# A change to a kernel

A Trainium2 kernel in Tile. Each change is traced through the code before it is run; then its result is given, and at the end why.

## The inputs

The reference program's inputs, by name, type and shape:

~~~text
L0_attn_a_x: float32 [2, 2048, 512]
L0_attn_a_W_rvk: float32 [1536, 512]
L0_attn_a_W_out: float32 [512, 512]
L0_attn_a_time_decay: float32 [512]
L0_attn_a_time_first: float32 [512]
L0_attn_b_in_proj_w: float32 [2048, 512]
L0_attn_b_conv_w: float32 [1024, 1, 4]
L0_attn_b_conv_b: float32 [1024]
L0_attn_b_x_proj_w: float32 [160, 1024]
L0_attn_b_dt_proj_w: float32 [1024, 128]
L0_attn_b_dt_proj_b: float32 [1024]
L0_attn_b_A_log: float32 [1024, 16]
L0_attn_b_D_param: float32 [1024]
L0_attn_b_out_proj_w: float32 [512, 1024]
L0_ffn_lut: float32 [16]
L0_ffn_gate_idx: int32 [1376, 512]
L0_ffn_up_idx: int32 [1376, 512]
L0_ffn_down_idx: int32 [512, 1376]
~~~

## The kernel

This version passes the check below.

~~~python
from contextlib import ExitStack
import concourse.bass as bass
import concourse.tile as tile
from concourse import mybir
from concourse.masks import make_identity
from concourse._compat import with_exitstack
F32 = mybir.dt.float32
I32 = mybir.dt.int32
AF = mybir.ActivationFunctionType
ALU = mybir.AluOpType
PSUM = bass.MemoryType.PSUM
DRAM = bass.MemoryType.DRAM
P = 128
NTOK = 4096
SEQ = 2048
C = 512
KC = C // P
FF = 1376
NF = (FF + P - 1) // P
NLUT = 16
DI = 1024
ND = DI // P
NS = 16
RK = 128
KCONV = 4
EPS = 1e-5
TA = 512
TB = 256
SLOTS = 32
NQ = NS // 4
TINY = 1e27
HUGE = 1e30
def rows(i):
    return min(P, FF - i * P)
class Line:
    def __init__(self):
        self.items = []
    def at(self, t, fn, *args):
        self.items.append((t, len(self.items), fn, args))
    def emit(self):
        for _, _, fn, args in sorted(self.items, key=lambda item: item[:2]):
            fn(*args)
@with_exitstack
def block_kernel(ctx: ExitStack, tc: tile.TileContext, a: dict, out: bass.AP):
    nc = tc.nc
    V, S, G, PE = nc.vector, nc.scalar, nc.gpsimd, nc.tensor
    const = ctx.enter_context(tc.tile_pool(name="const", bufs=1))
    dram = ctx.enter_context(tc.tile_pool(name="dram", bufs=1, space=DRAM))
    ident = const.tile([P, P], F32, name="ident")
    make_identity(nc, ident)
    mhalf = const.tile([P, 4], F32, name="mhalf")
    G.memset(mhalf, -0.5)
    lut = const.tile([P, NLUT], F32, name="lut")
    nc.sync.dma_start(lut, a["lut"].partition_broadcast(P))
    wff = [dram.tile([P, 3 * C], F32, name=f"wff{i}") for i in range(NF)]
    x1d = [dram.tile([TA, C], F32, name=f"x1d{i}") for i in range(NTOK // TA)]
    with ExitStack() as pa:
        wpool = pa.enter_context(tc.tile_pool(name="a_w", bufs=1))
        xp = pa.enter_context(tc.tile_pool(name="a_x", bufs=2))
        xnp = pa.enter_context(tc.tile_pool(name="a_xn", bufs=2))
        small = pa.enter_context(tc.tile_pool(name="a_small", bufs=2))
        carp = pa.enter_context(tc.tile_pool(name="a_car", bufs=2))
        wk = pa.enter_context(tc.tile_pool(name="a_wk", bufs=11))
        lp = pa.enter_context(tc.tile_pool(name="a_lut", bufs=1))
        mmp = pa.enter_context(tc.tile_pool(name="a_mm", bufs=5, space=PSUM))
        lkp = pa.enter_context(tc.tile_pool(name="a_lk", bufs=3, space=PSUM))
        wcol = wpool.tile([P, KC], F32, name="wcol")
        ucol = wpool.tile([P, KC], F32, name="ucol")
        nc.sync.dma_start(wcol, a["time_decay"])
        nc.sync.dma_start(ucol, a["time_first"])
        S.activation(wcol, wcol, AF.Exp)
        V.tensor_scalar(wcol, wcol, -1.0, None, ALU.mult)
        wu = wpool.tile([P, KC], F32, name="wu")
        nwu = wpool.tile([P, KC], F32, name="nwu")
        V.tensor_tensor(wu, wcol, ucol, ALU.add)
        V.tensor_scalar(nwu, wu, -1.0, None, ALU.mult)
        wrvk = wpool.tile([P, KC, 3 * C], F32, name="wrvk")
        wout = wpool.tile([P, KC, C], F32, name="wout")
        first = xp.tile([P, TA // P, C], F32, tag="x", name="x")
        nc.sync.dma_start(first, a["x"][:TA, :].rearrange("(j p) c -> p j c", p=P))
        for k in range(KC):
            nc.sync.dma_start(wrvk[:, k, :], a["w_rvk"][k * P : (k + 1) * P, :])
        nc.sync.dma_start(wout, a["w_out"].rearrange("(k p) d -> p k d", p=P))
        poly = wpool.tile([P, NLUT], I32, name="poly")
        V.tensor_copy(poly, lut.bitcast(I32))
        for k in range(4):
            half = poly.rearrange("p (a t b) -> p a t b", t=2, b=1 << k)
            V.tensor_tensor(half[:, :, 1, :], half[:, :, 1, :], half[:, :, 0, :], ALU.bitwise_xor)
        AA = dict(k=-1.258, r=-0.633, v=-0.836, head=-1.029, sig=-0.383, top=-0.977, e1=-0.75,
                  e2=-0.62, state=-0.495, vb=-0.271, car=-0.075, num=0.253, den=0.229, rec=0.247,
                  y=0.413, x=-3.46, stats=-3.029, stat=0.083, each=0.062, copy=0.119, fmul=0.867,
                  opened=-3.355, mean=-2.71, scale=-2.177, turn=-2.106, out=3.964, outs=0.02,
                  add=0.188, bits=(-3.02, 29.13), marks=(-4.09, 10.75), ahead=0.503, ff=(11.44,
                  31.66), ffln=10.705, fgate=0.559, fdown=2.36, times=0.284)
        NBITS = 8
        line = Line()
        def run(steps):
            next(steps, None)
        def spread(t, n):
            return [t[0] + (t[1] - t[0]) * (i + 0.5) / n for i in range(n)]
        def lookup(i):
            def it(name, bufs=1):
                return lp.tile([P, 3 * C], I32, tag=name, name=name, bufs=bufs)
            ix = it("m3")
            nc.sync.dma_start(ix, a["idx"][i])
            yield
            m = []
            for k in range(4):
                m.append(ix if k == 3 else it(f"m{k}"))
                V.tensor_scalar(m[k], ix, 31 - k, 31, ALU.logical_shift_left,
                                ALU.arith_shift_right)
                yield
            m01 = it("m01")
            V.tensor_tensor(m01, m[0], m[1], ALU.bitwise_and)
            yield
            t = it("t", 2)
            for hi in (3, 2, 1, 0):
                c = [poly[:, 4 * hi + n : 4 * hi + n + 1] for n in range(4)]
                to = t if hi == 3 else it("g")
                V.tensor_scalar(to, m[0], c[1], c[0], ALU.bitwise_and, ALU.bitwise_xor)
                yield
                V.scalar_tensor_tensor(to, m[1], c[2], to, ALU.bitwise_and, ALU.bitwise_xor)
                yield
                V.scalar_tensor_tensor(to, m01, c[3], to, ALU.bitwise_and, ALU.bitwise_xor)
                yield
                if hi == 1:
                    V.tensor_tensor(to, to, m[2], ALU.bitwise_and)
                    yield
                if hi < 3:
                    V.tensor_tensor(t, t, to, ALU.bitwise_xor)
                    yield
                if hi > 1:
                    V.tensor_tensor(t, t, m[5 - hi], ALU.bitwise_and)
                    yield
            nc.sync.dma_start(wff[i], t.bitcast(F32))
        BF16 = mybir.dt.bfloat16
        rest = wpool.tile([P, NLUT], F32, name="rest")
        wide = wpool.tile([P, NLUT], F32, name="wide")
        V.tensor_copy(rest, lut)
        pieces = wpool.tile([P, 3, NLUT, P], BF16, name="pieces")
        for q in range(3):
            piece = wpool.tile([P, NLUT], BF16, name=f"piece{q}")
            V.tensor_copy(piece, rest)
            V.tensor_copy(wide, piece)
            V.tensor_tensor(rest, rest, wide, ALU.subtract)
            for j in range(NLUT):
                S.activation(pieces[:, q, j, :], ident, AF.Copy, scale=wide[:, j : j + 1])
        def lookup_pe(i, times):
            box = {}
            def load():
                ix = lp.tile([P, 3 * C], I32, tag="ix", name="ix", bufs=2)
                nc.sync.dma_start(ix, a["idx"][i])
                box["ix"] = ix
            def cast():
                box["ixb"] = lp.tile([P, 3 * C], BF16, tag="ixb", name="ixb", bufs=1)
                S.copy(box["ixb"], box["ix"])
            def mark(j):
                box[j] = lp.tile([P, 3 * C], BF16, tag="one", name="one", bufs=3)
                V.tensor_scalar(box[j], box["ixb"], float(j), None, ALU.is_equal)
            def add(j):
                if j == 0:
                    box["w"] = [lkp.tile([P, C], F32, tag="lk", name="lk") for _ in range(3)]
                for q in range(3):
                    for b in range(3):
                        PE.matmul(box["w"][b], lhsT=pieces[:, q, j, :], rhs=box[j][:, b * C : (b + 1) * C],
                                  start=(j == 0 and q == 0), stop=(j == NLUT - 1 and q == 2))
            def take():
                t = lp.tile([P, 3 * C], I32, tag="t", name="t", bufs=2)
                for b in range(3):
                    S.copy(t.bitcast(F32)[:, b * C : (b + 1) * C], box["w"][b])
                nc.sync.dma_start(wff[i], t.bitcast(F32))
            line.at(times[0] - 1.0, load)
            line.at(times[0] - AA["ahead"] - 0.03, cast)
            for j in range(NLUT):
                line.at(times[j] - AA["ahead"], mark, j)
                line.at(times[j], add, j)
            line.at(times[-1] + 0.03, take)
        def layernorm(t, n, rows_of, box):
            def stats(j):
                if j == 0:
                    box["st"] = small.tile([P, n, 6], F32, tag=f"st{n}", name="st")
                    box["mv"] = small.tile([P, n, 2], F32, tag=f"mv{n}", name="mv")
                V.bn_stats(box["st"][:, j, :], rows_of(j))
                V.bn_aggr(box["mv"][:, j, :], box["st"][:, j, :])
            def mean():
                mv = box["mv"]
                rs = box["rs"] = small.tile([P, n, 1], F32, tag=f"rs{n}", name="rs")
                nm = box["nm"] = small.tile([P, n, 1], F32, tag=f"nm{n}", name="nm")
                G.tensor_scalar(rs, mv[:, :, 1:2], EPS, None, ALU.add)
                G.tensor_tensor(rs[:, :, 0], rs[:, :, 0], mhalf[:, :n], ALU.pow)
                G.tensor_tensor(nm, rs, mv[:, :, 0:1], ALU.mult)
                G.tensor_scalar(nm, nm, -1.0, None, ALU.mult)
            def scale(j):
                box["xn", j] = xnp.tile([P, C], F32, tag="xn", name="xn")
                S.activation(box["xn", j], rows_of(j), AF.Identity, bias=box["nm"][:, j, :],
                             scale=box["rs"][:, j, :])
            def turn(j):
                tr = box["tr", j] = mmp.tile([P, KC, P], F32, tag="mm", name="tr")
                for k in range(KC):
                    PE.transpose(tr[:, k, :], box["xn", j][:, k * P : (k + 1) * P], ident)
            def copy(j):
                S.copy(box["xnT"][:, :, j * P : (j + 1) * P], box["tr", j])
            line.at(t + AA["mean"], mean)
            for j in range(n):
                d = AA["each"] * j
                line.at(t + AA["stats"] + AA["stat"] * j, stats, j)
                line.at(t + AA["scale"] + d, scale, j)
                line.at(t + AA["turn"] + d, turn, j)
                line.at(t + AA["turn"] + d + AA["copy"], copy, j)
        def feed_forward(order, times):
            nj = TB // P
            x1 = x1d[0][:TB, :].rearrange("(j p) c -> p j c", p=P)
            box, ws, gus, hs = {}, {}, {}, {}
            def load():
                box["x"] = lp.tile([P, nj, C], F32, tag="fx", name="fx")
                nc.sync.dma_start(box["x"], x1)
                box["xnT"] = lp.tile([P, KC, TB], F32, tag="fT", name="fT")
            def fetch(n):
                w = lp.tile([P, 3 * C], I32, tag="ix", name="w", bufs=2).bitcast(F32)
                nc.sync.dma_start(w, wff[order[n]])
                ws[n] = w
            def gate(n):
                m = rows(order[n])
                if n == 0:
                    box["po"] = [lkp.tile([P, C], F32, tag="lk", name="po") for _ in range(nj)]
                gus[n] = lkp.tile([P, 2, TB], F32, tag="lk", name="gu")
                for d in range(2):
                    wd = ws[n][:, d * C : (d + 1) * C].rearrange("p (k f) -> p k f", k=KC)
                    for k in range(KC):
                        PE.matmul(gus[n][:m, d, :], lhsT=wd[:, k, :m], rhs=box["xnT"][:, k, :],
                                  start=(k == 0), stop=(k == KC - 1))
            def unit(n):
                m = rows(order[n])
                h = hs[n] = lp.tile([P, TB], F32, tag="fh", name="fh", bufs=2)
                S.activation(h[:m], gus[n][:m, 0, :], AF.Silu)
            def mul(n):
                m = rows(order[n])
                V.tensor_tensor(hs[n][:m], hs[n][:m], gus[n][:m, 1, :], ALU.mult)
            def down(n):
                m = rows(order[n])
                for j in range(nj):
                    PE.matmul(box["po"][j], lhsT=hs[n][:m, j * P : (j + 1) * P],
                              rhs=ws[n][:m, 2 * C :], start=(n == 0), stop=(n == NF - 1))
            def close():
                for j in range(nj):
                    V.tensor_tensor(box["x"][:, j, :], box["x"][:, j, :], box["po"][j], ALU.add)
                nc.sync.dma_start(x1, box["x"])
            line.at(AA["ffln"] + AA["stats"] - 0.5, load)
            layernorm(AA["ffln"], nj, lambda j: box["x"][:, j, :], box)
            for n, t in enumerate(times):
                line.at(t - 0.8, fetch, n)
                line.at(t, gate, n)
                line.at(t + AA["fgate"], unit, n)
                line.at(t + AA["fmul"], mul, n)
                line.at(t + AA["fdown"], down, n)
            line.at(times[-1] + AA["fdown"] + 0.1, close)
        def chunk(ci, t):
            box = {"nxt": {}}
            cars[ci] = box
            def load():
                box["x"] = xp.tile([P, TA // P, C], F32, tag="x", name="x")
                nc.sync.dma_start(
                    box["x"], a["x"][ci * TA : (ci + 1) * TA, :].rearrange("(j p) c -> p j c", p=P)
                )
            def open_():
                box["xnT"] = xp.tile([P, KC, TA], F32, tag="xnT", name="xnT")
            def out_(j):
                po = box["po", j] = mmp.tile([P, C], F32, tag="mm", name="po")
                for k in range(KC):
                    PE.matmul(po, lhsT=box["yT"][:, k, j * P : (j + 1) * P], rhs=wout[:, k, :],
                              start=(k == 0), stop=(k == KC - 1))
            def add(j):
                V.tensor_tensor(box["x"][:, j, :], box["x"][:, j, :], box["po", j], ALU.add)
                if j == TA // P - 1:
                    nc.sync.dma_start(x1d[ci].rearrange("(j p) c -> p j c", p=P), box["x"])
            if ci:
                line.at(t + AA["x"], load)
            else:
                box["x"] = first
            line.at(t + AA["opened"], open_)
            layernorm(t, TA // P, lambda j: box["x"][:, j, :], box)
            for c in range(KC):
                block(ci, c, t + c, box)
            for j in range(TA // P):
                line.at(t + AA["out"] + AA["outs"] * j, out_, j)
                line.at(t + AA["out"] + AA["outs"] * j + AA["add"], add, j)
        def block(ci, c, t, chunk):
            old, new = slice(0, TA), slice(1, TA + 1)
            w1 = wcol[:, c : c + 1]
            box = {}
            def proj(which):
                ps = box[which] = mmp.tile([P, TA], F32, tag="mm", name="ps")
                lo = which * C + c * P
                for k in range(KC):
                    PE.matmul(ps, lhsT=wrvk[:, k, lo : lo + P], rhs=chunk["xnT"][:, k, :],
                              start=(k == 0), stop=(k == KC - 1))
            def tile_(name):
                box[name] = wk.tile([P, TA], F32, tag="wk", name=name)
                return box[name]
            def sig():
                S.activation(tile_("sig"), box[0], AF.Sigmoid)
            def head():
                st3 = box["st3"] = wk.tile([P, 3, TA + 1], F32, tag="opq", name="opq", bufs=2)
                box["o"], box["p"], box["q"] = (st3[:, d, :] for d in range(3))
                if ci % (SEQ // TA) == 0:
                    V.memset(st3[:, 0, 0:1], -1e38)
                    V.memset(st3[:, 1:3, 0], 0.0)
                else:
                    S.copy(st3[:, :, 0], cars[ci - 1]["nxt"][:, :, c])
            def top():
                o = box["o"]
                V.tensor_tensor_scan(o[:, new], w1.to_broadcast([P, TA]), box[2], o[:, 0:1],
                                     ALU.add, ALU.max)
                V.scalar_tensor_tensor(tile_("e"), o[:, old], w1, box[2], ALU.add, ALU.subtract)
            def weights():
                a2 = box["a2"] = mmp.tile([P, TA], F32, tag="mm", name="a2")
                b2, e = tile_("b2"), box["e"]
                S.activation(b2, e, AF.Relu)
                S.activation(b2, b2, AF.Exp, scale=-1.0)
                S.activation(a2, e, AF.Relu, scale=-1.0)
                S.activation(a2, a2, AF.Exp, scale=-1.0)
            def weights_y():
                bb, aa, e = tile_("bb"), tile_("aa"), box["e"]
                S.activation(bb, e, AF.Relu, bias=nwu[:, c : c + 1])
                S.activation(bb, bb, AF.Exp, scale=-1.0)
                S.activation(aa, e, AF.Relu, bias=wu[:, c : c + 1], scale=-1.0)
                S.activation(aa, aa, AF.Exp, scale=-1.0)
            def state():
                bv, p, q = tile_("bv"), box["p"], box["q"]
                V.tensor_tensor(bv, box["b2"], box[1], ALU.mult)
                V.tensor_tensor_scan(p[:, new], box["a2"], bv, p[:, 0:1], ALU.mult, ALU.add)
                V.tensor_tensor_scan(q[:, new], box["a2"], box["b2"], q[:, 0:1], ALU.mult, ALU.add)
            def vb():
                V.tensor_tensor(tile_("vb"), box["bb"], box[1], ALU.mult)
            def car():
                if c == 0:
                    chunk["nxt"] = carp.tile([P, 3, KC], F32, tag="car", name="car")
                S.copy(chunk["nxt"][:, :, c], box["st3"][:, :, TA])
            def den():
                d = tile_("d")
                G.tensor_tensor(d, box["aa"], box["q"][:, old], ALU.mult)
                G.tensor_tensor(d, d, box["bb"], ALU.add)
            def num():
                aa, vb = box["aa"], box["vb"]
                G.tensor_tensor(aa, aa, box["p"][:, old], ALU.mult)
                G.tensor_tensor(vb, aa, vb, ALU.add)
                G.tensor_tensor(vb, vb, box["sig"], ALU.mult)
            def rec():
                r, d2 = tile_("rec"), mmp.tile([P, TA], F32, tag="mm", name="d2")
                S.activation(r, box["d"], AF.Ln)
                S.copy(d2, box["d"])
                S.activation(r, r, AF.Exp, scale=-1.0)
                box["d2"] = d2
            def times_rec():
                G.tensor_tensor(box["vb"], box["vb"], box["rec"], ALU.mult)
            def y():
                if c == 0:
                    chunk["yT"] = xp.tile([P, KC, TA], F32, tag="yT", name="yT", bufs=1)
                d2 = box["d2"]
                V.scalar_tensor_tensor(d2, d2, -1.0, box["rec"], ALU.mult, ALU.mult)
                V.scalar_tensor_tensor(chunk["yT"][:, c, :], d2, 2.0, box["vb"], ALU.add, ALU.mult)
            for name, which in (("k", 2), ("r", 0), ("v", 1)):
                line.at(t + AA[name], proj, which)
            for name, fn in (("head", head), ("sig", sig), ("top", top), ("e1", weights), ("e2", weights_y),
                             ("state", state), ("vb", vb), ("car", car), ("num", num), ("den", den),
                             ("rec", rec), ("times", times_rec), ("y", y)):
                line.at(t + AA[name], fn)
        cars = {}
        for ci in range(NTOK // TA):
            chunk(ci, KC * ci)
        npe = NF - NBITS
        done = []
        pt = spread(AA["marks"], npe * NLUT)
        for i in range(npe):
            lookup_pe(i, pt[NLUT * i : NLUT * (i + 1)])
            done.append((pt[NLUT * (i + 1) - 1], i))
        NSTEP = 23
        bt = spread(AA["bits"], NBITS * NSTEP)
        for i in range(NBITS):
            steps, ts = lookup(npe + i), bt[NSTEP * i : NSTEP * (i + 1)]
            line.at(ts[0] - (0.35 if i == 0 else 8.5 * (bt[1] - bt[0])), run, steps)
            for t in ts + [ts[-1] + 0.001]:
                line.at(t, run, steps)
            done.append((ts[-1], npe + i))
        feed_forward([i for _, i in sorted(done)], spread(AA["ff"], NF))
        with tc.manual_schedule():
            line.emit()
    with ExitStack() as pb:
        NWS, LEAD = 18, 8.0
        wpool = pb.enter_context(tc.tile_pool(name="b_w", bufs=1))
        xp = pb.enter_context(tc.tile_pool(name="b_x", bufs=8))
        wsp = pb.enter_context(tc.tile_pool(name="b_ws", bufs=NWS))
        tp = pb.enter_context(tc.tile_pool(name="b_T", bufs=4))
        hp = pb.enter_context(tc.tile_pool(name="b_h", bufs=7))
        up = pb.enter_context(tc.tile_pool(name="b_u", bufs=2))
        dp = pb.enter_context(tc.tile_pool(name="b_d", bufs=2))
        dbp = pb.enter_context(tc.tile_pool(name="b_db", bufs=6))
        accp = pb.enter_context(tc.tile_pool(name="b_acc", bufs=6))
        bcp = pb.enter_context(tc.tile_pool(name="b_bc", bufs=2))
        sgp = pb.enter_context(tc.tile_pool(name="b_sg", bufs=3))
        wk = pb.enter_context(tc.tile_pool(name="b_wk", bufs=2))
        small = pb.enter_context(tc.tile_pool(name="b_small", bufs=2))
        bcd_p = pb.enter_context(tc.tile_pool(name="b_bcd", bufs=2, space=DRAM))
        mmp = pb.enter_context(tc.tile_pool(name="b_mm", bufs=5, space=PSUM))
        dap = pb.enter_context(tc.tile_pool(name="b_dA", bufs=3, space=PSUM))
        cw = wpool.tile([P, ND, KCONV], F32, name="cw")
        cb = wpool.tile([P, ND], F32, name="cb")
        dtb = wpool.tile([P, ND], F32, name="dtb")
        dcol = wpool.tile([P, ND], F32, name="dcol")
        acol = wpool.tile([P, ND, NS], F32, name="acol")
        for tl, nm in ((cw, "conv_w"), (cb, "conv_b"), (dtb, "dt_b"), (dcol, "D"), (acol, "A_log")):
            nc.sync.dma_start(tl, a[nm])
        S.activation(acol, acol, AF.Exp)
        V.tensor_scalar(acol, acol, -1.0, -1.0 / TINY, ALU.mult, ALU.min)
        hst = wpool.tile([P, ND, NS], F32, name="hst")
        h0 = wpool.tile([P, ND, NS], F32, name="h0")
        G.memset(hst, 0.0)
        cst = wpool.tile([P, ND, KCONV - 1], F32, name="cst")
        wxp = wpool.tile([P, ND, RK + 2 * NS], F32, name="wxp")
        wdt = wpool.tile([P, DI], F32, name="wdt")
        nc.sync.dma_start(wxp, a["x_proj"].rearrange("(k p) d -> p k d", p=P))
        nc.sync.dma_start(wdt, a["dt_proj"])
        nchunk = NTOK // TB
        NJ = TB // P
        AT = dict(total=0.13, y=1.08, decay=1.1, grow=1.5, fold=2.75, gates=(2.59, 0.82, 24.96,
                  26.99), front=(6.05, 6.48, 7.41, 8.16), f2=(8.75, 8.93, 12.67, 14.17, 14.38,
                  16.88), f1=(21.88, 21.98, 24.35, 24.27, 29.8, 25.63), f2d=16.39, f1d=30.14,
                  x=11.42, step0=20.87, step1=9.48, step=2.56, exp=0.62, log=1.16, fix=2.12,
                  du=3.52, carry=3.52, zero=4.38, proj=2.49, frontln=3.04, f2ln=5.92, f1ln=18.95,
                  store=29.71, taps=1.03, conv=0.04, unit=1.86, add=0.6, silu=-0.29, hT=0.36,
                  scale=0.19, turn=0.82, g1ln=-5.01, g1=0.94, g1s=1.17, late=7.66, step1a=-5.72,
                  ahead=12.53, spread=2.01, gsilu=0.64)
        line = Line()
        xs = {}
        def mm(name="ps"):
            return mmp.tile([P, 2, TB], F32, tag="mm", name=name)
        class Stream:
            def __init__(self):
                self.wanted = []
            def piece(self, first, last, src):
                box = {}
                self.wanted.append((first, len(self.wanted), last, src, box))
                return box
            def lay(self):
                self.wanted.sort(key=lambda p: p[:2])
                free = []
                for n, (first, _, last, src, box) in enumerate(self.wanted):
                    t = first - LEAD
                    if n >= NWS:
                        t = max(t, max(free[: n - NWS + 1]) + 0.001)
                    assert t < first, (n, t, first)
                    free.append(last)
                    line.at(t, self.load, src, box)
            def load(self, src, box):
                box["w"] = wsp.tile([P, C], F32, tag="w", name="w")
                nc.sync.dma_start(box["w"], src)
        stream = Stream()
        def load_x(ci):
            xs[ci] = []
            for j in range(NJ):
                x1 = xp.tile([P, C], F32, tag="x", name="x")
                r = (ci * TB + j * P) % TA
                nc.sync.dma_start(x1, x1d[(ci * TB + j * P) // TA][r : r + P, :])
                xs[ci].append(x1)
        def store_x(ci):
            for j in range(NJ):
                r = ci * TB + j * P
                nc.sync.dma_start(out[r : r + P, :], xs[ci][j])
            del xs[ci]
        def ln(t, ci, box):
            def stats():
                box["xnT"] = tp.tile([P, KC, TB], F32, tag="xnT", name="xnT")
                st = small.tile([P, NJ, 6], F32, tag="st", name="st")
                mv = small.tile([P, NJ, 2], F32, tag="mv", name="mv")
                rs = small.tile([P, NJ, 1], F32, tag="rs", name="rs")
                for j in range(NJ):
                    V.bn_stats(st[:, j, :], xs[ci][j])
                    V.bn_aggr(mv[:, j, :], st[:, j, :])
                G.tensor_scalar(rs, mv[:, :, 1:2], EPS, None, ALU.add)
                G.tensor_tensor(rs[:, :, 0], rs[:, :, 0], mhalf[:, :NJ], ALU.pow)
                nrs = small.tile([P, NJ, 1], F32, tag="nrs", name="nrs")
                G.tensor_scalar(nrs, rs, -1.0, None, ALU.mult)
                box["mv"], box["rs"], box["nrs"] = mv, rs, nrs
            def scale(j):
                box["xn", j] = wk.tile([P, C], F32, tag="xn", name="xn")
                nm = small.tile([P, 1], F32, tag=f"nm{j}", name="nm")
                S.activation(nm, box["mv"][:, j, 0:1], AF.Copy, scale=box["nrs"][:, j, :])
                S.activation(box["xn", j], xs[ci][j], AF.Identity, bias=nm, scale=box["rs"][:, j, :])
            def turn(j):
                tr = mmp.tile([P, KC, P], F32, tag="mm", name="tr")
                for k in range(KC):
                    PE.transpose(tr[:, k, :], box["xn", j][:, k * P : (k + 1) * P], ident)
                S.copy(box["xnT"][:, :, j * P : (j + 1) * P], tr)
            line.at(t, stats)
            for j in range(NJ):
                line.at(t + AT["scale"] + 0.1 * j, scale, j)
                line.at(t + AT["turn"] + 0.1 * j, turn, j)
        def residual(times, ci, lhsT, src):
            po, n = [], len(times)
            w = [stream.piece(t, t + 0.01, src(i)) for i, t in enumerate(times)]
            def first():
                for j in range(NJ):
                    po.append(mmp.tile([P, C], F32, tag="mm", name="po"))
            def one(i):
                lw = lhsT(i)
                m = lw.shape[0]
                for j in range(NJ):
                    PE.matmul(po[j], lhsT=lw[:, j * P : (j + 1) * P], rhs=w[i]["w"][:m],
                              start=(i == 0), stop=(i == n - 1))
            def add(j):
                V.tensor_tensor(xs[ci][j], xs[ci][j], po[j], ALU.add)
            line.at(times[0], first)
            for i, t in enumerate(times):
                line.at(t + 0.005, one, i)
            for j in range(NJ):
                line.at(times[-1] + 0.3 + AT["add"] + 0.15 * j, add, j)
        def feed_forward(t_ln, times, td, dtd, ci):
            box, hT, ps = {}, {}, {}
            ln(t_ln, ci, box)
            def product(w, m, to):
                w = w["w"].rearrange("p (k f) -> p k f", k=KC)
                for k in range(KC):
                    PE.matmul(to[:m], lhsT=w[:, k, :m], rhs=box["xnT"][:, k, :],
                              start=(k == 0), stop=(k == KC - 1))
            def half(i, j, w):
                if i + 1 < NF:
                    ps[i, j] = mm("pgu"[j : j + 2])
                    for n in range(2):
                        product(w[n], P, ps[i, j][:, n, :])
                else:
                    if j == 0:
                        ps[i, 0] = ps[i, 1] = mm()
                    product(w[0], rows(i), ps[i, j][:, j, :])
            def gate(i):
                h = hp.tile([P, 2, TB], F32, tag="hT", name="hT")
                hT[i], hT[i + 1] = h[: rows(i), 0, :], h[:, 1, :]
                if i + 1 < NF:
                    S.activation(h, ps[i, 0], AF.Silu)
                else:
                    m = rows(i)
                    S.activation(h[:m, 0, :], ps[i, 0][:m, 0, :], AF.Silu)
                ps[i, "h"] = h
            def close(i):
                h = ps[i, "h"]
                if i + 1 < NF:
                    V.tensor_tensor(h, h, ps[i, 1], ALU.mult)
                else:
                    m = rows(i)
                    V.tensor_tensor(h[:m, 0, :], h[:m, 0, :], ps[i, 0][:m, 1, :], ALU.mult)
            for i, ti in zip(range(0, NF, 2), times):
                d = 0.65 if i + 1 < NF else 0.3
                for j in range(2):
                    tj = ti + d * j
                    w = [stream.piece(tj, tj + 0.01, wff[i + n][:, j * C : (j + 1) * C])
                         for n in range(min(2, NF - i))]
                    line.at(tj + 0.005, half, i, j, w)
                line.at(ti + d + AT["silu"], gate, i)
                line.at(ti + 2 * d + AT["hT"], close, i)
            residual([td + dtd * i for i in range(NF)], ci, lambda i: hT[i], lambda i: wff[i][:, 2 * C :])
        def front(t_ln, times, tx, ci, box):
            ln(t_ln, ci, box)
            xin, ps = {}, {}
            def product(cp, w):
                ps[cp] = mm()
                for j in range(2):
                    wj = w[j]["w"].rearrange("p (k f) -> p k f", k=KC)
                    for k in range(KC):
                        PE.matmul(ps[cp][:, j, :], lhsT=wj[:, k, :], rhs=box["xnT"][:, k, :],
                                  start=(k == 0), stop=(k == KC - 1))
            def copy(cp):
                two = slice(2 * cp, 2 * cp + 2)
                x = xin[cp] = wk.tile([P, 2, TB + KCONV - 1], F32, tag="xin", name="xin")
                if ci % (SEQ // TB) == 0:
                    G.memset(x[:, :, : KCONV - 1], 0.0)
                else:
                    S.copy(x[:, :, : KCONV - 1], cst[:, two, :])
                S.copy(x[:, :, KCONV - 1 :], ps[cp])
                S.copy(cst[:, two, :], x[:, :, TB:])
                for j in range(2):
                    c = 2 * cp + j
                    S.activation(ps[cp][:, j, :], ps[cp][:, j, :], AF.Identity,
                                 bias=cb[:, c : c + 1], scale=cw[:, c, KCONV - 1 : KCONV])
            def taps(cp, j):
                c = 2 * cp + j
                for i in range(KCONV - 1):
                    V.scalar_tensor_tensor(ps[cp][:, j, :], xin[cp][:, j, i : i + TB],
                                           cw[:, c, i : i + 1], ps[cp][:, j, :], ALU.mult, ALU.add)
            def unit(cp):
                if cp == 0:
                    box["u"] = up.tile([P, ND, TB], F32, tag="u", name="u")
                S.activation(box["u"][:, 2 * cp : 2 * cp + 2, :], ps[cp], AF.Silu)
            for cp, tp_ in enumerate(times):
                w = [stream.piece(tp_, tp_ + 0.01, a["in_proj"][2 * cp + j]) for j in range(2)]
                line.at(tp_ + 0.005, product, cp, w)
                line.at(tp_ + AT["conv"], copy, cp)
                for j in range(2):
                    line.at(tp_ + AT["taps"] + 0.35 * j, taps, cp, j)
                line.at(tp_ + AT["unit"], unit, cp)
            def x_product():
                p2 = mm()
                for j, (lo, m) in enumerate(((0, RK), (RK, 2 * NS))):
                    for c in range(ND):
                        PE.matmul(p2[:m, j, :], lhsT=wxp[:, c, lo : lo + m], rhs=box["u"][:, c, :],
                                  start=(c == 0), stop=(c == ND - 1))
                bcs = wk.tile([2 * NS, TB], F32, tag="bcs", name="bcs", bufs=1)
                S.copy(bcs, p2[: 2 * NS, 1, :])
                box["dtl"] = wk.tile([P, TB], F32, tag="dtl", name="dtl")
                S.copy(box["dtl"], p2[:, 0, :])
                box["bcd"] = bcd_p.tile([2 * NS, TB], F32, tag="bcd", name="bcd")
                nc.sync.dma_start(box["bcd"], bcs)
            line.at(tx, x_product)
        def step_size(t, box, half):
            ps, w1, lt = {}, {}, {}
            def product(q):
                if q == 0:
                    box["dl", half] = dp.tile([P, 4, TB], F32, tag="dl", name="dl")
                    box["du", half] = dp.tile([P, 4, TB], F32, tag="du", name="du")
                dl = box["dl", half]
                ps[q] = mm()
                for j in range(2):
                    c = 4 * half + 2 * q + j
                    PE.matmul(ps[q][:, j, :], lhsT=wdt[:, c * P : (c + 1) * P], rhs=box["dtl"],
                              start=True, stop=True)
                for j in range(2):
                    c = 4 * half + 2 * q + j
                    S.activation(dl[:, 2 * q + j, :], ps[q][:, j, :], AF.Relu, bias=dtb[:, c : c + 1])
                    S.activation(ps[q][:, j, :], ps[q][:, j, :], AF.Abs, bias=dtb[:, c : c + 1])
            def grow(q):
                S.activation(ps[q], ps[q], AF.Exp, scale=-1.0)
                w1[q] = wk.tile([P, 2, TB], F32, tag="w1", name="w1")
                S.activation(w1[q], ps[q], AF.Identity, bias=1.0)
            def log(q):
                lt[q] = wk.tile([P, 2, TB], F32, tag="lt", name="lt")
                S.activation(lt[q], w1[q], AF.Ln)
            def correct(q):
                V.scalar_tensor_tensor(ps[q], w1[q], 1.0, ps[q], ALU.subtract, ALU.subtract)
                V.tensor_tensor(lt[q], lt[q], ps[q], ALU.subtract)
            def close(q):
                two = slice(2 * q, 2 * q + 2)
                dl, du = box["dl", half], box["du", half]
                G.tensor_tensor(dl[:, two, :], dl[:, two, :], lt[q], ALU.add)
                G.tensor_tensor(du[:, two, :], dl[:, two, :],
                                box["u"][:, 4 * half + 2 * q : 4 * half + 2 * q + 2, :], ALU.mult)
            def carry(q):
                for j in range(2):
                    c = 4 * half + 2 * q + j
                    S.activation(h0[:, c, :], acol[:, c, :], AF.Exp,
                                 scale=box["dl", half][:, 2 * q + j, 0:1])
            def cut(q):
                c = 4 * half + 2 * q
                G.tensor_tensor(h0[:, c : c + 2, :], h0[:, c : c + 2, :], hst[:, c : c + 2, :], ALU.mult)
                G.memset(box["dl", half][:, 2 * q : 2 * q + 2, 0:1], HUGE)
            for q in range(2):
                tq = t + AT["step"] * q
                line.at(tq, product, q)
                line.at(tq + AT["exp"], grow, q)
                line.at(tq + AT["log"], log, q)
                line.at(tq + AT["fix"], correct, q)
                line.at(tq + AT["du"], close, q)
                line.at(tq + AT["carry"], carry, q)
                line.at(tq + AT["zero"], cut, q)
        def scan(t, gates, ci, box):
            y, sg, bs, cs, db, wi, acc = {}, {}, {}, {}, {}, {}, {}
            def load(half, q):
                for w, to in ((0, bs), (1, cs)):
                    b = to[half, q] = bcp.tile([P, 4, TB], F32, tag=f"bc{w}", name=f"bc{w}")
                    r = w * NS + 4 * q
                    nc.sync.dma_start(b, box["bcd"][r : r + 4, :].partition_broadcast(P))
            def gate(cp, w):
                ps = mm()
                for j in range(2):
                    wj = w[j]["w"].rearrange("p (k f) -> p k f", k=KC)
                    for k in range(KC):
                        PE.matmul(ps[:, j, :], lhsT=wj[:, k, :], rhs=box["xnT"][:, k, :],
                                  start=(k == 0), stop=(k == KC - 1))
                wi[cp] = ps
            def unit(cp):
                sg[cp] = sgp.tile([P, 2, TB], F32, tag="sg", name="sg")
                S.activation(sg[cp], wi[cp], AF.Silu)
            def grow(half, q, c4):
                d = db[half, q, c4] = dbp.tile([P, 4, TB], F32, tag="db", name="db")
                G.tensor_tensor(d, box["du", half][:, c4, :].unsqueeze(1).to_broadcast([P, 4, TB]),
                                bs[half, q], ALU.mult)
                if ci % (SEQ // TB):
                    G.tensor_tensor(d[:, :, 0], d[:, :, 0],
                                    h0[:, 4 * half + c4, 4 * q : 4 * q + 4], ALU.add)
            def decay(half, q, c4, m):
                h = db[half, q, c4, m] = dap.tile([P, 2, TB], F32, tag="dA", name="h")
                for n in range(2):
                    col = 4 * q + 2 * m + n
                    S.activation(h[:, n, :], box["dl", half][:, c4, :], AF.Exp,
                                 scale=acol[:, 4 * half + c4, col : col + 1])
            def run(half, q, c4, m):
                h, d = db[half, q, c4, m], db[half, q, c4]
                two = slice(2 * m, 2 * m + 2)
                def flat(x):
                    return x.rearrange("p n t -> p (n t)")
                V.tensor_tensor_scan(flat(h), flat(h), flat(d[:, two, :]), 0.0, ALU.mult, ALU.add)
                V.tensor_tensor(d[:, two, :], h, cs[half, q][:, two, :], ALU.mult)
                c, col = 4 * half + c4, 4 * q + 2 * m
                V.tensor_copy(hst[:, c, col : col + 2], h[:, :, TB - 1])
            def fold(half, q, c4):
                if ci == nchunk - 1:
                    return
                d, k = db[half, q, c4], (2 * half + c4 // 2, q // 2)
                G.tensor_tensor(d[:, 0:2, :], d[:, 0:2, :], d[:, 2:4, :], ALU.add)
                if q % 2 == 0 and c4 % 2 == 0:
                    acc[k] = accp.tile([P, 2, TB], F32, tag="acc", name="acc")
                to = acc[k][:, c4 % 2, :]
                if q % 2:
                    G.tensor_tensor(d[:, 0, :], d[:, 0, :], to, ALU.add)
                G.tensor_tensor(to, d[:, 0, :], d[:, 1, :], ALU.add)
            def spread(half, q, c4):
                c = 4 * half + c4
                if q == 0 and c % 2 == 0:
                    y[c // 2] = mm("y")
                for n in range(4):
                    PE.matmul(y[c // 2][:, c % 2, :], lhsT=ident, rhs=db[half, q, c4][:, n, :],
                              start=(q == 0 and n == 0 and c % 2 == 0),
                              stop=(q == NQ - 1 and n == 3 and c % 2 == 1), skip_group_check=True)
            def total(cp):
                if ci == nchunk - 1:
                    return
                y[cp] = mm("y")
                for j in range(2):
                    c = 2 * cp + j
                    S.activation(y[cp][:, j, :], box["u"][:, c, :], AF.Copy, scale=dcol[:, c : c + 1])
            def close(cp):
                if ci == nchunk - 1:
                    for j in range(2):
                        c = 2 * cp + j
                        V.scalar_tensor_tensor(y[cp][:, j, :], box["u"][:, c, :], dcol[:, c : c + 1],
                                               y[cp][:, j, :], ALU.mult, ALU.add)
                else:
                    for n in range(2):
                        V.tensor_tensor(y[cp], y[cp], acc[cp, n], ALU.add)
                V.tensor_tensor(box["u"][:, 2 * cp : 2 * cp + 2, :], sg[cp], y[cp], ALU.mult)
            for half in range(2):
                th = t + half * SLOTS / 2
                for cp in (2 * half, 2 * half + 1):
                    tg = gates[cp]
                    w = [stream.piece(tg, tg + 0.01, a["in_proj"][ND + 2 * cp + j]) for j in range(2)]
                    line.at(tg + 0.005, gate, cp, w)
                    line.at(tg + AT["gsilu"], unit, cp)
                    line.at(th + SLOTS / 2 + AT["total"] + 2.0 * (cp % 2), total, cp)
                    line.at(th + SLOTS / 2 + AT["y"] + 2.0 * (cp % 2), close, cp)
                for q in range(NQ):
                    line.at(th + 4 * q - 4.0, load, half, q)
                    for c4 in range(4):
                        s, k = th + 4 * q + c4, (half, q, c4)
                        line.at(s - AT["grow"], grow, *k)
                        for m in range(2):
                            line.at(s - AT["decay"] + 0.5 * m, decay, *k, m)
                            line.at(s + 0.5 * m, run, *k, m)
                        line.at(s + AT["fold"], fold, *k)
                        if ci == nchunk - 1:
                            line.at(s + AT["spread"], spread, *k)
        def project(times, ci, box):
            residual(times, ci, lambda c: box["u"][:, c, :],
                     lambda c: a["out_proj"][c * P : (c + 1) * P, :])
        boxes = {}
        for w in range(-1, nchunk + 1):
            t = SLOTS * w
            if 0 <= w < nchunk:
                scan(t, [t + g - 3.0 * (w == 0 and g < 5) for g in AT["gates"]], w, boxes[w])
                step_size(t + (AT["step1"] if w > 0 else AT["step1a"]), boxes[w], 1)
            if w > 0:
                early = AT["ahead"] if w == nchunk else 0.0
                project([t + AT["proj"] + 0.32 * i - early * (i < ND // 2) for i in range(ND)], w - 1,
                        boxes[w - 1])
                feed_forward(t + AT["f2ln"], [t + f for f in AT["f2"]], t + AT["f2d"], 0.33, w - 1)
                line.at(t + AT["store"], store_x, w - 1)
            if w == 0:
                line.at(t + AT["g1ln"] - 1.0, load_x, 1)
                feed_forward(t + AT["g1ln"], [t + AT["g1"] + AT["g1s"] * i for i in range(6)],
                             t + AT["g1"] + 5.5 * AT["g1s"], 0.33, 1)
            if -1 <= w < nchunk - 1:
                boxes[w + 1] = {}
                late = AT["late"] if w == 0 else 0.0
                front(t + AT["frontln"] + 1.15 * late, [t + f + late for f in AT["front"]], t + AT["x"] + late, w + 1,
                      boxes[w + 1])
                step_size(t + AT["step0"], boxes[w + 1], 0)
            if w == -1:
                line.at(t + AT["frontln"] - 3.0, load_x, 0)
            if w >= 0 and w + 2 < nchunk:
                line.at(t + 18.0, load_x, w + 2)
                feed_forward(t + AT["f1ln"], [t + f for f in AT["f1"]], t + AT["f1d"], 0.33, w + 2)
        stream.lay()
        with tc.manual_schedule():
            line.emit()
def kernel(**inputs):
    import numpy as np
    import concourse.bacc as bacc
    from concourse.bass_utils import run_bass_kernel_spmd
    def get(name):
        return np.asarray(inputs[name])
    def slices(v, n):
        v = np.pad(v, ((0, 0), (0, n * P - v.shape[1])))
        v = v.reshape(v.shape[0] // P, P, n, P).transpose(2, 1, 0, 3)
        return v.reshape(n, P, -1)
    def cols(v):
        v = v.reshape(v.shape[0] // P, P, *v.shape[1:])
        return np.swapaxes(v, 0, 1)
    x = get("L0_attn_a_x")
    arrays = {
        "x": x.reshape(NTOK, C),
        "w_rvk": get("L0_attn_a_W_rvk").T,
        "w_out": get("L0_attn_a_W_out").T,
        "time_decay": cols(get("L0_attn_a_time_decay")),
        "time_first": cols(get("L0_attn_a_time_first")),
        "in_proj": slices(get("L0_attn_b_in_proj_w").T, 2 * ND),
        "conv_w": cols(get("L0_attn_b_conv_w").reshape(DI, KCONV)),
        "conv_b": cols(get("L0_attn_b_conv_b")),
        "x_proj": get("L0_attn_b_x_proj_w").T,
        "dt_proj": get("L0_attn_b_dt_proj_w").T,
        "dt_b": cols(get("L0_attn_b_dt_proj_b")),
        "A_log": cols(get("L0_attn_b_A_log")),
        "D": cols(get("L0_attn_b_D_param")),
        "out_proj": get("L0_attn_b_out_proj_w").T,
        "lut": get("L0_ffn_lut").reshape(1, NLUT),
        "idx": np.concatenate(
            [slices(get("L0_ffn_gate_idx").T, NF), slices(get("L0_ffn_up_idx").T, NF),
             np.pad(get("L0_ffn_down_idx").T, ((0, NF * P - FF), (0, 0))).reshape(NF, P, C)],
            axis=2,
        ),
    }
    nc = bacc.Bacc("TRN2", target_bir_lowering=False, num_devices=1)
    given, args = {}, {}
    for name, v in arrays.items():
        v = np.ascontiguousarray(v)
        given[f"in_{name}"] = v
        args[name] = nc.dram_tensor(
            f"in_{name}", v.shape, mybir.dt.from_np(v.dtype), kind="ExternalInput"
        ).ap()
    out = nc.dram_tensor("out_x", (NTOK, C), F32, kind="ExternalOutput").ap()
    with tile.TileContext(nc) as tc:
        block_kernel(tc, args, out)
    r = run_bass_kernel_spmd(nc, [given], core_ids=[0])
    return r.results[0]["out_x"].reshape(x.shape)
~~~

## The check

Each version is built for the chip and then run in the instruction-level simulator with its race detector on. The run must end, and the outputs must be finite and agree with the reference within bounds. A version can fail by a data race, a semaphore race, a deadlock, NaN or inf, wrong values, a read of memory that it has not written, or a refusal by the build. The simulator fills memory that was never written with NaN and refuses most reads of bytes that still belong to an earlier tile. Tile gives a tile its slot at its first write; tiles of one tag take their slots in the order in which the code first writes them, while other ready work may be reordered; a deadlock over slots is found when the kernel is built. The race detector takes semaphore waits and drains, with what follows from them, as order. Queue order serves between TensorE's matmuls and transposes, except in the row-tile case below; on another engine it does not order a compute instruction's write after an earlier compute instruction's read, whatever the distance. It also counts as data races, when nothing orders them, two engines on one PSUM bank and 32-partition quadrant, reads included; two matmuls from different row tiles of one tiling mode into one bank and quadrant; and two Pool instructions in which different Q7 cores both read or both write the same 16 partitions, the cores being counted from each operand's start partition. A wait on an engine's compute instruction covers its earlier compute instructions. Most reads of SBUF or PSUM bytes last written under another tensor's name are refused, padding included.

## Change 1, to the kernel above

~~~diff
--- before.py
+++ after.py
@@ -401,8 +401,8 @@
         wk = pb.enter_context(tc.tile_pool(name="b_wk", bufs=2))
         small = pb.enter_context(tc.tile_pool(name="b_small", bufs=2))
         bcd_p = pb.enter_context(tc.tile_pool(name="b_bcd", bufs=2, space=DRAM))
-        mmp = pb.enter_context(tc.tile_pool(name="b_mm", bufs=5, space=PSUM))
-        dap = pb.enter_context(tc.tile_pool(name="b_dA", bufs=3, space=PSUM))
+        mmp = pb.enter_context(tc.tile_pool(name="b_mm", bufs=4, space=PSUM))
+        dap = pb.enter_context(tc.tile_pool(name="b_dA", bufs=2, space=PSUM))
         cw = wpool.tile([P, ND, KCONV], F32, name="cw")
         cb = wpool.tile([P, ND], F32, name="cb")
         dtb = wpool.tile([P, ND], F32, name="dtb")
@@ -685,20 +685,20 @@
                     G.tensor_tensor(d[:, :, 0], d[:, :, 0],
                                     h0[:, 4 * half + c4, 4 * q : 4 * q + 4], ALU.add)
             def decay(half, q, c4, m):
-                h = db[half, q, c4, m] = dap.tile([P, 2, TB], F32, tag="dA", name="h")
-                for n in range(2):
-                    col = 4 * q + 2 * m + n
+                if m == 0:
+                    db[half, q, c4, "h"] = dap.tile([P, 4, TB], F32, tag="dA", name="h")
+                h = db[half, q, c4, "h"]
+                for n in (2 * m, 2 * m + 1):
+                    col = 4 * q + n
                     S.activation(h[:, n, :], box["dl", half][:, c4, :], AF.Exp,
                                  scale=acol[:, 4 * half + c4, col : col + 1])
-            def run(half, q, c4, m):
-                h, d = db[half, q, c4, m], db[half, q, c4]
-                two = slice(2 * m, 2 * m + 2)
+            def run(half, q, c4):
+                h, d = db[half, q, c4, "h"], db[half, q, c4]
                 def flat(x):
                     return x.rearrange("p n t -> p (n t)")
-                V.tensor_tensor_scan(flat(h), flat(h), flat(d[:, two, :]), 0.0, ALU.mult, ALU.add)
-                V.tensor_tensor(d[:, two, :], h, cs[half, q][:, two, :], ALU.mult)
-                c, col = 4 * half + c4, 4 * q + 2 * m
-                V.tensor_copy(hst[:, c, col : col + 2], h[:, :, TB - 1])
+                V.tensor_tensor_scan(flat(h), flat(h), flat(d), 0.0, ALU.mult, ALU.add)
+                V.tensor_tensor(d, h, cs[half, q], ALU.mult)
+                V.tensor_copy(hst[:, 4 * half + c4, 4 * q : 4 * q + 4], h[:, :, TB - 1])
             def fold(half, q, c4):
                 if ci == nchunk - 1:
                     return
@@ -751,7 +751,7 @@
                         line.at(s - AT["grow"], grow, *k)
                         for m in range(2):
                             line.at(s - AT["decay"] + 0.5 * m, decay, *k, m)
-                            line.at(s + 0.5 * m, run, *k, m)
+                        line.at(s, run, *k)
                         line.at(s + AT["fold"], fold, *k)
                         if ci == nchunk - 1:
                             line.at(s + AT["spread"], spread, *k)
~~~

### Trace

1. Diff in order.
   - Pools: `b_mm` goes from 5 buffers to 4 and `b_dA` from 3 to 2, both PSUM.
   - `decay`: one tile `[P, 4, TB]` of tag dA, made at m == 0, stored under key `"h"`; m = 1 writes indices 2 and 3.
   - `run`: loses m. It scans 4*256 = 1024 elements, multiplies all of `cs[half, q]`, and copies four states into `hst`.
   - Timeline: one `run` at s replaces runs at s and s+0.5.

2. PSUM space. A dA tile is 4*256*4 = 4096 B, two banks, so two of them take 4 banks. An mm tile is 2*256*4 = 2048 B, so four take 4 banks. The total is 8 banks, 16 KiB, exactly what the Trainium skill gives per partition in its PSUM page. It fits.

3. Is the longer scan legal and right? `flat(h)` has 1024 fp32 over two adjacent banks, written and read by VectorE at 4-byte elements. The other input, `flat(d)`, is SBUF, so only one tensor stream comes from PSUM apart from the in-place output. No matmul writes dA, so the one-bank limit of a matmul does not apply. Across the joins at 256, 512 and 768, `G.memset(box["dl", half][..., 0:1], HUGE)` makes the decay exp(-huge) = 0, so each state restarts. Initial 0.0 covers index 0. The values agree with the two-scan form.

4. `decay` columns: m = 0 gives n = 0, 1 and col = 4q, 4q+1; m = 1 gives n = 2, 3 and col = 4q+2, 4q+3. The old col was 4q+2m+n with n in 0..1, the same set. Slot `h[:, n]` pairs with `d[:, n]`. The `hst` copy takes four last columns into `4 * q : 4 * q + 4`. Every byte is written before the scan.

5. dA slots in emission order. For slot s the tile is first written at s-1.1 and last read in `run` at s. The next tile starts at s-0.1, before run(s), so two are live; the one after starts at s+0.9, after run(s). Two buffers hold. ScalarE writing one tile while VectorE reads another meets different banks, because each tile owns whole banks.

6. Is one `run` at s early enough for its inputs? The second decay is at s-0.6 and grow is at s-1.5, both earlier. `fold` at s+2.75 and `spread` at s+2.01 come later. `cut` and `h0` are unaffected, since grow precedes the run as before; the moved `hst` write for columns 2 and 3 is only half a slot earlier. `h0` is multiplied by `hst` in `cut`: for half 0 at window time 20.87+4.38 = 25.25, after half 0's last run at 15. For half 1 in w > 0 it is 9.48+4.38 = 13.86 for q = 0, before half 1's first run at 16, and 2.56 later, 16.42, for q = 1, which touches only c4 = 2 and 3, before their first run at 18. Both groups finish as before.

7. mm slots, an ordinary middle window (times relative to t). Lifetimes:
   - At 9.585: front ps3 (8.165 to 10.02), f2 up tile (9.405 to 10.41), step_size (9.48 to 11.60) and the next up tile make 4.
   - At 16.885: y[0] (16.13 to 17.08), two po of f2 (16.395 to about 20.7) and the last gate/up tile make 4.
   - At 25.005: step q = 1 (23.43 to 25.55), gate cp = 2 (24.965 to 25.60) and two up tiles make 4.
   
   Four buffers are just enough here.

8. Last scanned window, ci = 15, t = 480. `total` returns early, and y comes from `spread`, which holds its tile through a whole half. `spread` makes y[c // 2] at th+2.01 (c4 = 0) and th+4.01 (c4 = 2):
   - y[0]: 2.01 to close at 16+1.08 = 17.08.
   - y[1]: 4.01 to 19.08.
   - y[2]: 18.01 to 33.08.
   - y[3]: 20.01 to 35.08.

9. Does anything in this window exceed four? At 2.595 the live tiles are y[0], the previous window's y[3] (2.13 to 3.08), two po of project (2.495 to about 5.7) and gate cp = 0: five. At 16.885 it is y[0], y[1], two po and the f2 tile: again five. In these places the wait might be only a delay. At 16.885 TensorE stalls until VectorE's close(0), which needs spread(0, 3, 1) at 15.01 and sg[0], both already issued, so no ring follows from that place alone.

10. Second half of the same window. `early = AT["ahead"] if w == nchunk` moves the last project: its first time is 512 + 2.49 - 12.53 = 501.96, that is 21.96 in window 15. `first` makes two po and `one(0)` writes both at about 21.965. Their last reads are the adds after i = 7 at 512+4.73, about 37.6 and 37.8. Live from 21.965: y[2], y[3], po[0], po[1]. All four slots are held. The earlier f2 po tiles ended at about 20.7, and step_size(…, 0) and f1 do not run for w = 15.

11. Next mm tile: `gate(2)` at 24.96+0.005, with `ps = mm()` and its matmuls. Which of the four can be released without it?
   - y[2] is released by `close(2)`, whose last line is `V.tensor_tensor(box["u"][...], sg[cp], y[cp], ALU.mult)`. It reads sg[2], made by `unit(2)` from `wi[2]`, which is this very gate tile.
   - y[3] is released by `close(3)`, which reads sg[3] from gate(3) at 26.99, a later tile of the same tag.
   - po[0] and po[1] are released by `add`, after matmuls with i = 4..7 that read u columns written by close(2) and close(3).
   
   All four wait on gate(2), and gate(2) waits on one of the four. With five buffers gate(2) took the fifth slot, and after unit(2) that slot served gate(3).

12. Could reordering open the ring? First writes of one tag keep code order: y[2], y[3], po, po, gate(2). The y tiles must be written before gate(2), and so must both po. No order of ready work removes a holder. `accp` and `sgp` play no part.

13. Weighing. The dA merge itself is sound: banks, reset at joins, columns and two slots all close. The fault is the cut from 5 to 4 mm buffers. The slot cycle in the last window's second half holds on every schedule and is found while the kernel is built, before any simulation. No illegal operand comes ahead of it. The forecast is a deadlock over PSUM slots of tag mm.

Verdict before the run: it deadlocks (chance of passing: 3 in 100).

### Result

The version deadlocked.

~~~text
DeadlockException: Deadlock detected!
Tile ps_24244 (needed by I-24245, InstMatmult from kernel.py::674) is waiting for a slot of tag 'mm' of pool 'b_mm' (bufs=4); all of that tag's slots are held by po_24185, po_24186, y_24101, y_24155.
Tile db_24303 (needed by I-24304, InstTensorTensor from kernel.py::682) is waiting for a slot of tag 'db' (without tag= or offset=, a tile's tag is its name) of pool 'b_db' (bufs=6); all of that tag's slots are held by db_24179, db_24200, db_24219, db_24238, db_24262, db_24279.
Tile w_24409 (needed by I-24410, InstDMACopy from kernel.py::456) is waiting for a slot of tag 'w' (without tag= or offset=, a tile's tag is its name) of pool 'b_ws' (bufs=18); all of that tag's slots are held by w_24065, w_24067, w_24120, w_24122, w_24308, w_24320, w_24324, w_24329, w_24371, w_24373, w_24375, w_24377, w_24386, w_24388, w_24390, w_24392, w_24403, w_24405.
If the tiles on a line above must be live at the same time, raise bufs= for their tag or give some of them another tag.
  line 836, in kernel: with tile.TileContext(nc) as tc:
~~~

## Trying a fix

Steps 10 and 11 found this: ps_24244 is gate(2), y_24101 and y_24155 are y[2] and y[3], and po_24185 and po_24186 are the last project's tiles. That project must open after unit(3), so `ahead` shrinks. The db and w waits likely follow from the stall.

~~~diff
--- before.py
+++ after.py
@@ -430,5 +430,5 @@
                   store=29.71, taps=1.03, conv=0.04, unit=1.86, add=0.6, silu=-0.29, hT=0.36,
                   scale=0.19, turn=0.82, g1ln=-5.01, g1=0.94, g1s=1.17, late=7.66, step1a=-5.72,
-                  ahead=12.53, spread=2.01, gsilu=0.64)
+                  ahead=6.5, spread=2.01, gsilu=0.64)
         line = Line()
         xs = {}
~~~

The last project now opens at 512 + 2.49 - 6.5 = 507.99, or 27.99 in window 15. Gate(2) and gate(3) end at 25.60 and 27.63, each beside y[2] and y[3] only. The po pair then makes four, and the next mm tile comes at 518.74, after every close and add. Both dA and mm keep 4 banks. Earlier windows keep their order and had already been placed. A fault in the merged scan that the deadlock hid is the remaining risk. Chance of passing: 88 in 100.

The patched version passed the check.

The run confirms that opening the project later removes the slot cycle and that the merged scan passes; the patched version was not run on a chip. The patch cures the fault for the check. It gives up 6.03 of the 12.53 by which this project led. "That project must open after unit(3)" is too strong: opening after `gate(3)` has its tile suffices, or `gate(2)` and `gate(3)` could move before 21.96, untested.

## Why change 1 failed

The deciding rule is the check's: a tile gets its slot at its first write, and tiles of one tag are first written in code order. A cycle forms when every holder's release needs a tile of that tag written later. Before the change a fifth `b_mm` slot served `gate(2)` and then `gate(3)`, beside two `y` and two `po` tiles.

On a chip. The build stops while the instructions are being ordered, so no program exists and nothing reaches a chip.

The trace in hindsight. Steps 10 and 11 decided it and hold.

Step 9 left open whether five wanted tiles at 2.595 and 16.885 only delay; the build got past both. The step missed a third such place in window 15: at 9.585 `y[0]`, `y[1]`, the f2 up tile of 9.405, the `step_size` tile of 9.48 and the next up tile make five, and the build got past that as well. The patched version leaves all three places as they were and passed.

Steps 2, 3, 5 and 7 (space, the 1024-element scan, two `dA` slots, four `mm` slots in an ordinary window) are supported by the patched version, which keeps all of them.

To carry over. When a PSUM pool's `bufs` is cut, count live tiles of the tag in the special last iteration too, and for each holder ask whether its release needs a tile of the same tag that is first written later.
